# A change to a kernel

A Trainium2 kernel in Tile for eight cores. Each change is traced through the code before it is run; then its result is given, and at the end why.

## The inputs

From the reference program:

~~~python
kernel_name = 'mk_xattn_ffn_d1_seqx_r4_0d354f'
~~~

The reference program's inputs, by name, type and shape, before any split over the cores:

~~~text
x: bfloat16 [4, 512, 256]
ctx_1024: bfloat16 [4, 512, 256]
mask_Bx1x1xS2_ff0: bfloat16 [4, 1, 1, 512]
L0_xattn_W_Q: bfloat16 [16, 256, 64]
L0_xattn_W_K: bfloat16 [16, 256, 64]
L0_xattn_W_V: bfloat16 [16, 256, 64]
L0_xattn_W_O: bfloat16 [16, 64, 256]
L0_xattn_b_Q: bfloat16 [16, 64]
L0_xattn_b_K: bfloat16 [16, 64]
L0_xattn_b_V: bfloat16 [16, 64]
L0_xattn_b_O: bfloat16 [256]
L0_ffn_shared_w1: bfloat16 [512, 256]
L0_ffn_shared_w2: bfloat16 [256, 512]
L0_ffn_expert_w1: bfloat16 [8, 512, 256]
L0_ffn_expert_w2: bfloat16 [8, 256, 512]
L0_ffn_router_w: bfloat16 [8, 256]
L0_ffn_ln_gamma: bfloat16 [256]
L0_ffn_ln_beta: bfloat16 [256]
~~~

## The kernel

This version passes the check below. Lines that stand in the diff are not repeated here, as marked.

~~~python
# ... lines 1 to 7 stand in the diff
ALU = mybir.AluOpType
AX = mybir.AxisListType
ALL = ("core_a", "core_b", "hbm")
GROUPS = [list(range(8))]
# ... lines 12 to 18 stand in the diff
        "L0_ffn_shared_w1": (ALL, None),
        "L0_ffn_shared_w2": (ALL, None),
# ... lines 21 to 26 stand in the diff
    wq, wk, wv, wo = (ins["L0_xattn_W_" + c] for c in "QKVO")
    bq, bk, bv, bo = (ins["L0_xattn_b_" + c] for c in "QKVO")
    sw1, sw2 = ins["L0_ffn_shared_w1"], ins["L0_ffn_shared_w2"]
    ew1, ew2 = ins["L0_ffn_expert_w1"], ins["L0_ffn_expert_w2"]
    rw, gam, bet = ins["L0_ffn_router_w"], ins["L0_ffn_ln_gamma"], ins["L0_ffn_ln_beta"]
# ... lines 32 to 342 stand in the diff
~~~

## The check

Each version is built for the chip and then run in the instruction-level simulator with its race detector on. The run must end, and the outputs must be finite and agree with the reference within bounds. A version can fail by a data race, a semaphore race, a deadlock, NaN or inf, wrong values, a read of memory that it has not written, or a refusal by the build. The simulator fills memory that was never written with NaN and refuses most reads of bytes that still belong to an earlier tile. Tile gives a tile its slot at its first write; tiles of one tag take their slots in the order in which the code first writes them, while other ready work may be reordered; a deadlock over slots is found when the kernel is built.

## Change 1, to the kernel above

~~~diff
--- before.py
+++ after.py
@@ -1,7 +1,6 @@
 import concourse.bass as bass
 from concourse import mybir
 from concourse.masks import make_identity
-from concourse.kernels.custom_comms.mesh import tile_mesh_allgather_device
 F32 = mybir.dt.float32
 BF16 = mybir.dt.bfloat16
 ACT = mybir.ActivationFunctionType
@@ -12,7 +11,7 @@
 EPS = 1e-5
 SHIFT = 20.0
 def input_shard_spec():
-    return {
+    spec = {
         "x": (("core_a", "core_b"), None, None),
         "ctx_1024": (("core_a", "core_b"), None, None),
         "mask_Bx1x1xS2_ff0": (("core_a", "core_b"), None, None, None),
@@ -21,6 +20,11 @@
         "L0_ffn_expert_w1": (ALL, None, None),
         "L0_ffn_expert_w2": (ALL, None, None),
     }
+    for c in "QKVO":
+        spec["L0_xattn_W_" + c] = ("hbm", None, None)
+    for c in "QKV":
+        spec["L0_xattn_b_" + c] = ("hbm", None)
+    return spec
 def kernel(tc, ins, outs):
     nc = tc.nc
     x, ctx, amask = ins["x"], ins["ctx_1024"], ins["mask_Bx1x1xS2_ff0"]
@@ -32,311 +36,367 @@
     out = outs[0]
     V, S, T, G = nc.vector, nc.scalar, nc.tensor, nc.gpsimd
     par_sp = nc.sync.partition_id() % 2
-    par_g = nc.vector.partition_id() % 2
-    with (
-        tc.sbuf_pool(name="const", bufs=1) as cp,
-        tc.sbuf_pool(name="work", bufs=2) as wp,
-        tc.psum_pool(name="psw", bufs=2) as psw,
-        tc.psum_pool(name="pss", bufs=4) as pss,
-    ):
-        ctx_t = cp.tile([128, 4, 256], BF16, name="ctx_t")
-        nc.sync.dma_start(ctx_t[:], ctx[0].rearrange("(k p) m -> p k m", p=128))
-        wk_t = cp.tile([128, 2, 1024], BF16, name="wk_t")
-        for j in range(2):
-            nc.scalar.dma_start(wk_t[:, j, :].rearrange("p (h d) -> p h d", d=64), wk.rearrange("h (j p) d -> j p h d", j=2)[j])
-        x_t = cp.tile([128, 2, 256], BF16, name="x_t")
-        nc.sync.dma_start(
-            x_t[:].unsqueeze(2),
-            x[0].rearrange("(t p two) m -> p t two m", t=2, two=2)[:, :, bass.ds(par_sp, 1), :],
-        )
-        rows = cp.tile([48, 128], BF16, name="rows")
-        nc.sync.dma_start(rows[0:8, :], bq.rearrange("(c a) d -> c (a d)", a=2))
-        nc.sync.dma_start(rows[8:16, :], bk.rearrange("(c a) d -> c (a d)", a=2))
-        nc.sync.dma_start(rows[16:24, :], bv.rearrange("(c a) d -> c (a d)", a=2))
-        nc.sync.dma_start(rows[24:26, :], gam.rearrange("(c p) -> c p", p=128))
-        nc.sync.dma_start(rows[26:28, :], bet.rearrange("(c p) -> c p", p=128))
-        nc.sync.dma_start(rows[28:44, :], rw.rearrange("e (c p) -> (e c) p", p=128))
-        nc.sync.dma_start(rows[44:48, :], amask[0, 0].rearrange("a (c p) -> (a c) p", p=128))
-        wq_t = cp.tile([128, 2, 1024], BF16, name="wq_t")
-        for j in range(2):
-            nc.scalar.dma_start(wq_t[:, j, :].rearrange("p (h d) -> p h d", d=64), wq.rearrange("h (j p) d -> j p h d", j=2)[j])
-        wv_t = cp.tile([128, 2, 1024], BF16, name="wv_t")
-        for j in range(2):
-            nc.sync.dma_start(wv_t[:, j, :].rearrange("p (h d) -> p h d", d=64), wv.rearrange("h (j p) d -> j p h d", j=2)[j])
-        w1n = cp.tile([128, 4, 256], BF16, name="w1n")
-        nc.sync.dma_start(w1n[:], ew1[0].rearrange("(k p) m -> p k m", p=128))
-        w2n = cp.tile([128, 2, 512], BF16, name="w2n")
-        nc.sync.dma_start(w2n[:], ew2[0].rearrange("(k p) m -> p k m", p=128))
-        s1n = cp.tile([64, 256], BF16, name="s1n")
-        nc.sync.dma_start(s1n[:], sw1[:, :])
-        s2n = cp.tile([32, 512], BF16, name="s2n")
-        nc.sync.dma_start(s2n[:], sw2[:, :])
-        wo_t = cp.tile([128, 8, 256], BF16, name="wo_t")
-        nc.scalar.dma_start(wo_t[:], wo.rearrange("h d m -> (h d) m").rearrange("(c p) m -> p c m", p=128))
-        bo_t = cp.tile([128, 256], BF16, name="bo_t")
-        nc.sync.dma_start(bo_t[:], bo[:].unsqueeze(0).to_broadcast([128, 256]))
-        ident = cp.tile([128, 128], BF16, name="ident")
-        make_identity(nc, ident[:])
-        m2 = cp.tile([128, 64, 2], BF16, name="m2")
-        G.memset(m2[:], 1.0)
-        G.affine_select(
-            out=m2[:], in_=m2[:], compare_op=ALU.is_ge, fill=0.0, base=0,
-            pattern=[[2, 64], [1, 2]], channel_multiplier=-1,
-        )
-        msk = cp.tile([128, 64], BF16, name="msk")
-        V.tensor_copy(msk[:].unsqueeze(2), m2[:, :, bass.ds(par_g, 1)])
-        desc = cp.tile([128, 8], F32, name="desc")
-        G.iota(desc[:], pattern=[[-1, 8]], base=8, channel_multiplier=0, allow_small_or_imprecise_dtypes=True)
-        mhalf = cp.tile([128, 2], F32, name="mhalf")
-        G.memset(mhalf[:], -0.5)
-        nshift = cp.tile([128, 1], F32, name="nshift")
-        G.memset(nshift[:], -SHIFT)
-        S.preload_act_table(ACT.Exp)
-        rps = pss.tile([128, 48], BF16, tag="s", name="rps")
-        T.transpose(rps[:], rows[:], ident[0:48, 0:48])
-        vec = cp.tile([128, 48], F32, name="vec")
-        V.tensor_copy(vec[:], rps[:])
-        rwT = cp.tile([128, 16], BF16, name="rwT")
-        V.tensor_copy(rwT[:], rps[:, 28:44])
-        em = cp.tile([128, 4], F32, name="em")
-        S.activation(em[:], vec[:, 44:48], ACT.Exp)
-        cT = cp.tile([128, 2, 512], BF16, name="cT")
-        for j in range(2):
-            ps = pss.tile([128, 512], BF16, tag="s", name="ps_c")
+    pid_v = nc.vector.partition_id()
+    par_v = pid_v % 2
+    peer_v = nc.s_assert_within(pid_v + 1 - 2 * par_v, 0, 7)
+    cp_cm = tc.sbuf_pool(name="const", bufs=1)
+    wp_cm = tc.sbuf_pool(name="work", bufs=2)
+    psw_cm = tc.psum_pool(name="psw", bufs=2)
+    pss_cm = tc.psum_pool(name="pss", bufs=4)
+    with cp_cm as cp, wp_cm as wp, psw_cm as psw, pss_cm as pss:
+        wall = cp.tile([128, 8, 2048], BF16, name="wall")
+        wsh1 = cp.tile([128, 2, 512], BF16, name="wsh1")
+        wsh2 = cp.tile([128, 4, 256], BF16, name="wsh2")
+        recv = cp.tile([128, 8, 512], BF16, name="recv")
+        every = [cp.tile([128, 8, 256], BF16, name=f"every{t}") for t in range(2)]
+        with tc.collective(
+            replica_groups=GROUPS,
+            shared_outs=[wall[:], wsh1[:], wsh2[:], recv[:], every[0][:], every[1][:]],
+            sems=4,
+        ) as cc:
+            s_w, s_x, s_y0, s_y1 = cc.sems
+            ctx_t = cp.tile([128, 4, 256], BF16, name="ctx_t")
+            nc.sync.dma_start(ctx_t[:], ctx[0].rearrange("(k p) m -> p k m", p=128))
+            wk_t = cp.tile([128, 2, 512], BF16, name="wk_t")
+            wq_t = cp.tile([128, 2, 512], BF16, name="wq_t")
+            wv_t = cp.tile([128, 2, 512], BF16, name="wv_t")
+            def load_w(dst, src):
+                for j in range(2):
+                    nc.scalar.dma_start(
+                        dst[:, j, :].rearrange("p (h d) -> p h d", d=64),
+                        src.rearrange("h (j p) d -> j p h d", j=2)[j],
+                    )
+            load_w(wk_t, wk)
+            rows = cp.tile([34, 128], BF16, name="rows")
+            nc.sync.dma_start(rows[0:4, :], bk.rearrange("(c a) d -> c (a d)", a=2))
+            nc.sync.dma_start(rows[4:8, :], bq.rearrange("(c a) d -> c (a d)", a=2))
+            x_t = cp.tile([128, 2, 2, 256], BF16, name="x_t")
+            xv = x[0].rearrange("(t p two) m -> p t two m", t=2, two=2)
+            nc.sync.dma_start(x_t[:, 0].unsqueeze(2), xv[:, :, bass.ds(1 - par_sp, 1), :])
+            nc.sync.dma_start(x_t[:, 1].unsqueeze(2), xv[:, :, bass.ds(par_sp, 1), :])
+            nc.sync.dma_start(rows[8:12, :], amask[0, 0].rearrange("a (c p) -> (a c) p", p=128))
+            nc.sync.dma_start(rows[12:16, :], bv.rearrange("(c a) d -> c (a d)", a=2))
+            load_w(wq_t, wq)
+            load_w(wv_t, wv)
+            w1n = cp.tile([128, 4, 256], BF16, name="w1n")
+            nc.sync.dma_start(w1n[:], ew1[0].rearrange("(k p) m -> p k m", p=128))
+            w2n = cp.tile([128, 2, 512], BF16, name="w2n")
+            nc.sync.dma_start(w2n[:], ew2[0].rearrange("(k p) m -> p k m", p=128))
+            s1n = cp.tile([64, 256], BF16, name="s1n")
+            nc.sync.dma_start(s1n[:], sw1[:, :])
+            s2n = cp.tile([32, 512], BF16, name="s2n")
+            nc.sync.dma_start(s2n[:], sw2[:, :])
+            wo_t = cp.tile([128, 4, 256], BF16, name="wo_t")
+            nc.sync.dma_start(wo_t[:], wo.rearrange("h d m -> (h d) m").rearrange("(c p) m -> p c m", p=128))
+            bo_t = cp.tile([128, 256], BF16, name="bo_t")
+            nc.sync.dma_start(bo_t[:], bo[:].unsqueeze(0).to_broadcast([128, 256]))
+            rows2 = cp.tile([20, 128], BF16, name="rows2")
+            nc.sync.dma_start(rows2[0:2, :], gam.rearrange("(c p) -> c p", p=128))
+            nc.sync.dma_start(rows2[2:4, :], bet.rearrange("(c p) -> c p", p=128))
+            nc.sync.dma_start(rows2[4:20, :], rw.rearrange("e (c p) -> (e c) p", p=128))
+            ident = cp.tile([128, 128], BF16, name="ident")
+            make_identity(nc, ident[:])
+            mhalf = cp.tile([128, 4], F32, name="mhalf")
+            G.memset(mhalf[:], -0.5)
+            nshift = cp.tile([128, 1], F32, name="nshift")
+            G.memset(nshift[:], -SHIFT)
+            m2 = cp.tile([128, 64, 2], BF16, name="m2")
+            G.memset(m2[:], 1.0)
+            G.affine_select(
+                out=m2[:], in_=m2[:], compare_op=ALU.is_ge, fill=0.0, base=0,
+                pattern=[[2, 64], [1, 2]], channel_multiplier=-1,
+            )
+            desc = cp.tile([128, 8], F32, name="desc")
+            G.iota(desc[:], pattern=[[-1, 8]], base=8, channel_multiplier=0, allow_small_or_imprecise_dtypes=True)
+            pT0 = [cp.tile([128, 4, 256], BF16, name=f"pT0{i}") for i in range(2)]
+            pT1 = [cp.tile([128, 4, 512], BF16, name=f"pT1{i}") for i in range(2)]
+            for p in pT0 + pT1:
+                G.memset(p[:, :, 0:64], 0.0)
+            S.preload_act_table(ACT.Exp)
+            cT = cp.tile([128, 2, 512], BF16, name="cT")
+            for j in range(2):
+                ps = pss.tile([128, 512], BF16, tag="s", name="ps_c")
+                for k in range(4):
+                    T.transpose(ps[:, k * 128:(k + 1) * 128], ctx_t[:, k, j * 128:(j + 1) * 128], ident[:])
+                (V.tensor_copy if j == 0 else S.copy)(cT[:, j, :], ps[:])
+            vec = cp.tile([128, 16], F32, name="vec")
+            rps = pss.tile([128, 16], BF16, tag="s", name="rps")
+            T.transpose(rps[:], rows[0:16, :], ident[0:16, 0:16])
+            V.tensor_copy(vec[:], rps[:])
+            em = cp.tile([128, 4], F32, name="em")
+            S.activation(em[:], vec[:, 8:12], ACT.Exp)
+            KT = cp.tile([128, 4, 512], BF16, name="KT")
+            QT = cp.tile([128, 4, 512], BF16, name="QT")
+            Va = cp.tile([128, 4, 8, 65], BF16, name="Va")
             for k in range(4):
-                T.transpose(ps[:, k * 128:(k + 1) * 128], ctx_t[:, k, j * 128:(j + 1) * 128], ident[:])
-            (V.tensor_copy if j == 0 else S.copy)(cT[:, j, :], ps[:])
-        def ln_stats(src, mean, r, double):
-            st = wp.tile([128, 2, 6], F32, name="st")
-            mv = wp.tile([128, 2, 2], F32, name="mv")
-            for t in range(2):
-                V.bn_stats(st[:, t, :], src[:, t, :])
-                V.bn_aggr(mv[:, t, :], st[:, t, :])
-            V.tensor_copy(mean[:], mv[:, :, 0])
-            ve = wp.tile([128, 2], F32, name="ve")
-            if double:
-                V.tensor_scalar(ve[:], mv[:, :, 1], 1.0 + EPS, EPS * EPS, op0=ALU.mult, op1=ALU.add)
-            else:
-                V.tensor_scalar(ve[:], mv[:, :, 1], EPS, None, op0=ALU.add)
-            G.tensor_tensor(r[:], ve[:], mhalf[:], op=ALU.pow)
-        mean1 = cp.tile([128, 2], F32, name="mean1")
-        r1 = cp.tile([128, 2], F32, name="r1")
-        ln_stats(x_t, mean1, r1, False)
-        xn = cp.tile([128, 2, 256], BF16, name="xn")
-        for t in range(2):
-            V.tensor_scalar(xn[:, t, :], x_t[:, t, :], mean1[:, t:t + 1], r1[:, t:t + 1], op0=ALU.subtract, op1=ALU.mult)
-        xT = cp.tile([128, 2, 256], BF16, name="xT")
-        ps = pss.tile([128, 512], BF16, tag="s", name="ps_x")
-        for j in range(2):
-            for t in range(2):
-                T.transpose(ps[:, j * 256 + t * 128: j * 256 + (t + 1) * 128], xn[:, t, j * 128:(j + 1) * 128], ident[:])
-        V.tensor_copy(xT[:].rearrange("p j q -> p (j q)"), ps[:])
-        xb = cp.tile([128, 2, 256], F32, name="xb")
-        for t in range(2):
-            G.tensor_tensor(xb[:, t, :], x_t[:, t, :], bo_t[:], op=ALU.add)
-        KT = cp.tile([128, 8, 512], BF16, name="KT")
-        QT = cp.tile([128, 8, 256], BF16, name="QT")
-        Va = cp.tile([128, 4, 16, 65], BF16, name="Va")
-        def kproj(c2):
-            ps = psw.tile([128, 2, 512], F32, tag="w", name="ps_k")
-            for i in range(2):
-                c = 2 * c2 + i
-                for j in range(2):
-                    T.matmul(ps[:, i, :], wk_t[:, j, 128 * c:128 * c + 128], cT[:, j, :], start=(j == 0), stop=(j == 1))
-            for i in range(2):
-                c = 2 * c2 + i
-                if i == 0:
-                    V.tensor_scalar(KT[:, c, :], ps[:, i, :], vec[:, 8 + c:9 + c], None, op0=ALU.add)
+                G.tensor_copy(Va[:, k, :, 64:65].rearrange("p h o -> p (h o)"), em[:, k:k + 1].to_broadcast([128, 8]))
+            def proj(dst, w, rhs, vcol, c2):
+                ps = psw.tile([128, 2, 512], F32, tag="w", name="ps_p")
+                for i in range(2):
+                    c = 2 * c2 + i
+                    for j in range(2):
+                        T.matmul(ps[:, i, :], w[:, j, 128 * c:128 * c + 128], rhs[:, j, :], start=(j == 0), stop=(j == 1))
+                    if i == 0:
+                        V.tensor_scalar(dst[:, c, :], ps[:, i, :], vec[:, vcol + c:vcol + c + 1], None, op0=ALU.add)
+                    else:
+                        S.activation(dst[:, c, :], ps[:, i, :], ACT.Identity, bias=vec[:, vcol + c:vcol + c + 1])
+            for c2 in range(2):
+                proj(KT, wk_t, cT, 0, c2)
+            def rstd(dst, ve):
+                G.tensor_tensor(dst, ve, mhalf[:, 0:ve.shape[1]], op=ALU.pow)
+            st1 = cp.tile([128, 4, 6], F32, name="st1")
+            mv1 = cp.tile([128, 4, 2], F32, name="mv1")
+            ve1 = cp.tile([128, 4], F32, name="ve1")
+            r1 = cp.tile([128, 4], F32, name="r1")
+            xn = cp.tile([128, 4, 256], BF16, name="xn")
+            xT = cp.tile([128, 2, 512], BF16, name="xT")
+            for i in range(4):
+                V.bn_stats(st1[:, i, :], x_t[:, i // 2, i % 2, :])
+                V.bn_aggr(mv1[:, i, :], st1[:, i, :])
+            V.tensor_scalar(ve1[:], mv1[:, :, 1], EPS, None, op0=ALU.add)
+            rstd(r1[:], ve1[:])
+            for i in range(4):
+                V.tensor_scalar(xn[:, i, :], x_t[:, i // 2, i % 2, :], mv1[:, i, 0:1], r1[:, i:i + 1], op0=ALU.subtract, op1=ALU.mult)
+            for j in range(2):
+                ps = pss.tile([128, 512], BF16, tag="s", name="ps_x")
+                for i in range(4):
+                    T.transpose(ps[:, i * 128:(i + 1) * 128], xn[:, i, j * 128:(j + 1) * 128], ident[:])
+                (V.tensor_copy if j == 0 else S.copy)(xT[:, j, :], ps[:])
+            for c2 in range(2):
+                proj(QT, wq_t, xT, 4, c2)
+            for k2 in range(2):
+                ps = psw.tile([128, 2, 512], F32, tag="w", name="ps_v")
+                for i in range(2):
+                    k = 2 * k2 + i
+                    for j in range(2):
+                        T.matmul(ps[:, i, :], cT[:, j, k * 128:(k + 1) * 128], wv_t[:, j, :], start=(j == 0), stop=(j == 1))
+                    src = ps[:, i, :].rearrange("p (h d) -> p h d", d=64)
+                    if i == 0:
+                        S.activation(Va[:, k, :, 0:64], src, ACT.Copy, scale=em[:, k:k + 1])
+                    else:
+                        V.tensor_scalar(Va[:, k, :, 0:64], src, em[:, k:k + 1], None, op0=ALU.mult)
+            snd = cp.tile([128, 2304], BF16, name="snd")
+            junk = cp.tile([128, 512], BF16, name="junk")
+            def quant(src, rows_, n, w, name, on_act):
+                sc = cp.tile([128, n], F32, name=name + "sc")
+                hs = cp.tile([128, 2, n], F32, name=name + "hs")
+                if on_act:
+                    for i in range(n):
+                        S.activation(junk[0:rows_, 0:w], src[:, i, :], ACT.Abs, accum_out=sc[0:rows_, i:i + 1])
                 else:
-                    S.activation(KT[:, c, :], ps[:, i, :], ACT.Identity, bias=vec[:, 8 + c:9 + c])
-        def qproj(c4):
-            ps = psw.tile([128, 4, 256], F32, tag="w", name="ps_q")
-            for i in range(4):
-                c = 4 * c4 + i
-                for j in range(2):
-                    T.matmul(ps[:, i, :], wq_t[:, j, 128 * c:128 * c + 128], xT[:, j, :], start=(j == 0), stop=(j == 1))
-            for i in range(4):
-                c = 4 * c4 + i
-                V.tensor_scalar(QT[:, c, :], ps[:, i, :], vec[:, c:c + 1], None, op0=ALU.add)
-        def vproj(k):
-            ps = psw.tile([128, 2, 512], F32, tag="w", name="ps_v")
-            for g in range(2):
-                for j in range(2):
-                    T.matmul(ps[:, g, :], cT[:, j, k * 128:(k + 1) * 128], wv_t[:, j, 512 * g:512 * g + 512], start=(j == 0), stop=(j == 1))
-            src = ps[:].rearrange("p g (h d) -> p (g h) d", d=64)
-            if k % 2 == 0:
-                S.activation(Va[:, k, :, 0:64], src, ACT.Copy, scale=em[:, k:k + 1])
-            else:
-                V.tensor_scalar(Va[:, k, :, 0:64], src, em[:, k:k + 1], None, op0=ALU.mult)
-        for k in range(4):
-            G.tensor_copy(Va[:, k, :, 64:65].rearrange("p h o -> p (h o)"), em[:, k:k + 1].to_broadcast([128, 16]))
-        for c2 in range(4):
-            kproj(c2)
-        for c4 in range(2):
-            qproj(c4)
-        for k in range(4):
-            vproj(k)
-        snd = cp.tile([128, 2304], BF16, name="snd")
-        def quant(src, rows_, n, w, name):
-            sc = wp.tile([128, n], F32, name=name + "sc")
-            V.tensor_reduce(sc[0:rows_], src, axis=AX.X, op=ALU.add, apply_absolute_value=True)
-            hs = wp.tile([128, n], F32, name=name + "hs")
-            nh = wp.tile([128, n], F32, name=name + "nh")
-            V.tensor_scalar(sc[0:rows_], sc[0:rows_], 1.0 / w, 1e-5, op0=ALU.mult, op1=ALU.max)
-            V.tensor_scalar(hs[0:rows_], sc[0:rows_], 0.5, None, op0=ALU.mult)
-            V.tensor_scalar(nh[0:rows_], sc[0:rows_], -0.5, None, op0=ALU.mult)
-            a = wp.tile([128, n, w], BF16, name=name + "a")
-            b = wp.tile([128, n, w], BF16, name=name + "b")
-            for i in range(n):
-                V.tensor_scalar(a[0:rows_, i, :], src[:, i, :], hs[0:rows_, i:i + 1], sc[0:rows_, i:i + 1], op0=ALU.is_gt, op1=ALU.mult)
-                V.tensor_scalar(b[0:rows_, i, :], src[:, i, :], nh[0:rows_, i:i + 1], sc[0:rows_, i:i + 1], op0=ALU.is_lt, op1=ALU.mult)
-            V.tensor_tensor(a[0:rows_], a[0:rows_], b[0:rows_], op=ALU.subtract)
-            return a
-        q1 = quant(w1n[:], 128, 4, 256, "q1")
-        ps = pss.tile([128, 1024], BF16, tag="s", name="ps_w1")
-        for d in range(2):
-            for f in range(4):
-                T.transpose(ps[:, d * 512 + f * 128: d * 512 + (f + 1) * 128], q1[:, f, d * 128:(d + 1) * 128], ident[:])
-        V.tensor_copy(snd[:, 0:1024], ps[:])
-        q2 = quant(w2n[:], 128, 2, 512, "q2")
-        ps = pss.tile([128, 1024], BF16, tag="s", name="ps_w2")
-        for f in range(4):
-            for d in range(2):
-                T.transpose(ps[:, f * 256 + d * 128: f * 256 + (d + 1) * 128], q2[:, d, f * 128:(f + 1) * 128], ident[:])
-        V.tensor_copy(snd[:, 1024:2048], ps[:])
-        p1 = quant(s1n[:].unsqueeze(1), 64, 1, 256, "p1")
-        p2 = quant(s2n[:].unsqueeze(1), 32, 1, 512, "p2")
-        ps = pss.tile([128, 256], BF16, tag="s", name="ps_sh")
-        for d in range(2):
-            T.transpose(ps[:, d * 64:(d + 1) * 64], p1[0:64, 0, d * 128:(d + 1) * 128], ident[0:64, 0:64])
-        for f in range(4):
-            T.transpose(ps[:, 128 + f * 32: 128 + (f + 1) * 32], p2[0:32, 0, f * 128:(f + 1) * 128], ident[0:32, 0:32])
-        V.tensor_copy(snd[:, 2048:2304], ps[:])
-        wall = cp.tile([128, 8, 2048], BF16, name="wall")
-        wsh1 = cp.tile([128, 2, 8, 64], BF16, name="wsh1")
-        wsh2 = cp.tile([128, 4, 8, 32], BF16, name="wsh2")
-        tile_mesh_allgather_device(tc, wsh1[:].rearrange("p d r f -> p d (r f)"), snd[:, 2048:2176].rearrange("p (d f) -> p d f", d=2), "R p d f -> S p d (R f)", replica_groups=GROUPS)
-        tile_mesh_allgather_device(tc, wsh2[:].rearrange("p d r f -> p d (r f)"), snd[:, 2176:2304].rearrange("p (d f) -> p d f", d=4), "R p d f -> S p d (R f)", replica_groups=GROUPS)
-        tile_mesh_allgather_device(tc, wall[:], snd[:, 0:2048], "R p f -> S p R f", replica_groups=GROUPS)
-        z = cp.tile([128, 2, 16, 64], BF16, name="z")
-        lsum = cp.tile([128, 2, 16], F32, name="lsum")
-        def attend(quad):
-            pT = wp.tile([128, 4, 640], BF16, name="pT")
-            lo = psw.tile([128, 2, 512], F32, tag="w", name="ps_lo")
-            for pr in range(2):
-                c = 2 * quad + pr
-                ps = psw.tile([128, 2, 512], F32, tag="w", name="ps_s")
-                for k, o, n in ((0, 0, 256), (1, 256, 192), (3, 448, 64), (2, None, 128)):
-                    for a in range(2):
-                        dst = ps[:, a, o:o + n] if o is not None else lo[:, a, pr * 128:(pr + 1) * 128]
-                        T.matmul(dst, KT[64 * a:64 * a + 64, c, k * 128:(k + 1) * 128], QT[64 * a:64 * a + 64, c, 256 - n:256], start=True, stop=True)
-                S.activation(pT[:, 2 * pr:2 * pr + 2, 0:512], ps[:], ACT.Exp, bias=nshift[:, 0:1], scale=0.125)
-            S.activation(
-                pT[:, :, 512:640].rearrange("p (r a) q -> p a r q", a=2),
-                lo[:, :, 0:256].rearrange("p a (r q) -> p a r q", r=2),
-                ACT.Exp, bias=nshift[:, 0:1], scale=0.125,
-            )
-            for o in (0, 256, 448, 512):
-                G.tensor_tensor(
-                    pT[:, :, o:o + 64], pT[:, :, o:o + 64],
-                    msk[:].unsqueeze(1).to_broadcast([128, 4, 64]), op=ALU.mult,
-                )
-            for t in range(2):
+                    V.tensor_reduce(sc[0:rows_], src, axis=AX.X, op=ALU.add, apply_absolute_value=True)
+                V.tensor_scalar(sc[0:rows_], sc[0:rows_], 1.0 / w, 1e-5, op0=ALU.mult, op1=ALU.max)
+                V.tensor_scalar(hs[0:rows_, 0], sc[0:rows_], 0.5, None, op0=ALU.mult)
+                V.tensor_scalar(hs[0:rows_, 1], sc[0:rows_], -0.5, None, op0=ALU.mult)
+                a = cp.tile([128, n, w], BF16, name=name + "a")
+                b = cp.tile([128, n, w], BF16, name=name + "b")
+                for i in range(n):
+                    V.tensor_scalar(a[0:rows_, i, :], src[:, i, :], hs[0:rows_, 0, i:i + 1], sc[0:rows_, i:i + 1], op0=ALU.is_gt, op1=ALU.mult)
+                    V.tensor_scalar(b[0:rows_, i, :], src[:, i, :], hs[0:rows_, 1, i:i + 1], sc[0:rows_, i:i + 1], op0=ALU.is_lt, op1=ALU.mult)
+                    (G if n > 1 else V).tensor_tensor(a[0:rows_, i, :], a[0:rows_, i, :], b[0:rows_, i, :], op=ALU.subtract)
+                return a
+            q1 = quant(w1n[:], 128, 4, 256, "q1", True)
+            q2 = quant(w2n[:], 128, 2, 512, "q2", True)
+            p1 = quant(s1n[:].unsqueeze(1), 64, 1, 256, "p1", False)
+            p2 = quant(s2n[:].unsqueeze(1), 32, 1, 512, "p2", False)
+            def quant_t():
+                ps = pss.tile([128, 1024], BF16, tag="s", name="ps_w1")
+                for d in range(2):
+                    for f in range(4):
+                        T.transpose(ps[:, d * 512 + f * 128: d * 512 + (f + 1) * 128], q1[:, f, d * 128:(d + 1) * 128], ident[:])
+                V.tensor_copy(snd[:, 0:1024], ps[:])
+                ps = pss.tile([128, 1024], BF16, tag="s", name="ps_w2")
+                for f in range(4):
+                    for d in range(2):
+                        T.transpose(ps[:, f * 256 + d * 128: f * 256 + (d + 1) * 128], q2[:, d, f * 128:(f + 1) * 128], ident[:])
+                V.tensor_copy(snd[:, 1024:2048], ps[:])
+                ps = pss.tile([128, 256], BF16, tag="s", name="ps_sh")
+                for d in range(2):
+                    T.transpose(ps[:, d * 64:(d + 1) * 64], p1[0:64, 0, d * 128:(d + 1) * 128], ident[0:64, 0:64])
+                for f in range(4):
+                    T.transpose(ps[:, 128 + f * 32: 128 + (f + 1) * 32], p2[0:32, 0, f * 128:(f + 1) * 128], ident[0:32, 0:32])
+                V.tensor_copy(snd[:, 2048:2304], ps[:])
+                inc = cc.remote_dma_broadcast_einops(
+                    wsh1[:], snd[:, 2048:2176].rearrange("p (d f) -> p d f", d=2), remote_sem=s_w, repeat="R p d f -> S p d (R f)")
+                inc += cc.remote_dma_broadcast_einops(
+                    wsh2[:], snd[:, 2176:2304].rearrange("p (d f) -> p d f", d=4), remote_sem=s_w, repeat="R p d f -> S p d (R f)")
+                inc += cc.remote_dma_broadcast_einops(wall[:], snd[:, 0:2048], remote_sem=s_w, repeat="R p f -> S p R f")
+                cc.wait_inc(s_w, inc, acquire=[wall[:], wsh1[:], wsh2[:]])
+            msk = cp.tile([128, 2, 64], BF16, name="msk")
+            V.tensor_copy(msk[:, 0, :].unsqueeze(2), m2[:, :, bass.ds(1 - par_v, 1)])
+            V.tensor_copy(msk[:, 1, :].unsqueeze(2), m2[:, :, bass.ds(par_v, 1)])
+            z = cp.tile([128, 2, 2, 8, 64], BF16, name="z")
+            rl = cp.tile([128, 2, 2, 8], F32, name="rl")
+            KB = (((1, 64, 64), (0, 128, 128)), ((3, 64, 64), (2, 128, 128), (1, 256, 128), (0, 384, 128)))
+            def scores(s, t, q, pT):
+                if t == 0:
+                    ps = psw.tile([128, 2, 512], F32, tag="w", name="ps_s")
+                for pr in range(2):
+                    c = 2 * q + pr
+                    if t == 1:
+                        ps = psw.tile([128, 2, 512], F32, tag="w", name="ps_s")
+                    base = 192 * pr if t == 0 else 0
+                    q1_ = 256 * s + 128 * (t + 1)
+                    for k, o, n in KB[t]:
+                        for a in range(2):
+                            T.matmul(
+                                ps[:, a, base + o - 64:base + o - 64 + n],
+                                KT[64 * a:64 * a + 64, c, k * 128:(k + 1) * 128],
+                                QT[64 * a:64 * a + 64, c, q1_ - n:q1_], start=True, stop=True)
+                    if t == 1:
+                        S.activation(pT[:, 2 * pr:2 * pr + 2, 64:512], ps[:, :, 0:448], ACT.Exp, bias=nshift[:, 0:1], scale=0.125)
+                if t == 0:
+                    S.activation(
+                        pT[:, :, 64:256].rearrange("p (r a) q -> p a r q", a=2),
+                        ps[:, :, 0:384].rearrange("p a (r q) -> p a r q", r=2),
+                        ACT.Exp, bias=nshift[:, 0:1], scale=0.125)
+                pv = pT[:, :, 64:192].rearrange("p h (b q) -> p h b q", b=2)
+                V.tensor_tensor(pv, pv, msk[:, s, :].unsqueeze(1).unsqueeze(1).to_broadcast([128, 4, 2, 64]), op=ALU.mult)
+            def values(s, t, q, pT):
                 po = pss.tile([128, 4, 65], F32, tag="s", name="ps_o")
                 for i in range(4):
-                    h = 4 * quad + i
-                    if t == 0:
-                        blocks = ((0, 0, 128, 0), (1, 256, 64, 64))
-                    else:
-                        blocks = ((0, 128, 128, 0), (1, 320, 128, 0), (2, 512, 128, 0), (3, 448, 64, 64))
-                    for bi, (k, o, m, po0) in enumerate(blocks):
-                        T.matmul(po[po0:po0 + m, i, :], pT[:, i, o:o + m], Va[:, k, h, :], start=(bi == 0), stop=(bi == len(blocks) - 1), skip_group_check=True)
-                V.tensor_copy(lsum[:, t, 4 * quad:4 * quad + 4], po[:, :, 64])
-                rl = wp.tile([128, 4], F32, name="rl")
-                V.reciprocal(rl[:], lsum[:, t, 4 * quad:4 * quad + 4])
-                V.tensor_tensor(z[:, t, 4 * quad:4 * quad + 4, :], po[:, :, 0:64], rl[:].unsqueeze(2).to_broadcast([128, 4, 64]), op=ALU.mult)
-        for quad in range(4):
-            attend(quad)
-        zT = cp.tile([128, 8, 256], BF16, name="zT")
-        x1 = cp.tile([128, 2, 256], F32, name="x1")
-        for g in range(2):
-            ps = pss.tile([128, 4, 256], BF16, tag="s", name="ps_z")
-            for i in range(4):
-                c = 4 * g + i
-                for t in range(2):
-                    T.transpose(ps[:, i, t * 128:(t + 1) * 128], z[:, t, 2 * c:2 * c + 2, :], ident[:])
-            for i in range(4):
-                c = 4 * g + i
-                V.tensor_scalar(zT[:, c, :], ps[:, i, :], vec[:, 16 + c:17 + c], None, op0=ALU.add)
-        for t in range(2):
-            po = pss.tile([128, 256], F32, tag="s", name="ps_wo")
-            for c in range(8):
-                T.matmul(po[:], zT[:, c, t * 128:(t + 1) * 128], wo_t[:, c, :], start=(c == 0), stop=(c == 7))
-            V.tensor_tensor(x1[:, t, :], po[:], xb[:, t, :], op=ALU.add)
-        mean2 = cp.tile([128, 2], F32, name="mean2")
-        r2 = cp.tile([128, 2], F32, name="r2")
-        ln_stats(x1, mean2, r2, True)
-        hn = cp.tile([128, 2, 256], BF16, name="hn")
-        for t in range(2):
-            V.tensor_scalar(hn[:, t, :], x1[:, t, :], mean2[:, t:t + 1], r2[:, t:t + 1], op0=ALU.subtract, op1=ALU.mult)
-        ps = pss.tile([128, 2, 256], BF16, tag="s", name="ps_h")
-        for d in range(2):
-            for t in range(2):
-                T.transpose(ps[:, d, t * 128:(t + 1) * 128], hn[:, t, d * 128:(d + 1) * 128], ident[:])
-        hT = cp.tile([128, 2, 256], BF16, name="hT")
-        for d in range(2):
-            V.tensor_scalar(hT[:, d, :], ps[:, d, :], vec[:, 24 + d:25 + d], vec[:, 26 + d:27 + d], op0=ALU.mult, op1=ALU.add)
-        pl = pss.tile([128, 2, 8], F32, tag="s", name="ps_l")
-        for t in range(2):
-            for d in range(2):
-                T.matmul(pl[:, t, :], hT[:, d, t * 128:(t + 1) * 128], rwT[:, bass.ds(d, 8, 2)], start=(d == 0), stop=(d == 1))
-        nmx = cp.tile([128, 2], F32, name="nmx")
-        lg = cp.tile([128, 2, 8], F32, name="lg")
-        V.tensor_copy(lg[:], pl[:])
-        V.tensor_reduce(nmx[:], lg[:], axis=AX.X, op=ALU.max, negate=True)
-        ex = cp.tile([128, 2, 8], F32, name="ex")
-        sm = cp.tile([128, 2], F32, name="sm")
-        oh = cp.tile([128, 2, 8], F32, name="oh")
-        mo = cp.tile([128, 2], F32, name="mo")
-        gate = cp.tile([128, 2, 8], F32, name="gate")
-        for t in range(2):
-            S.activation(ex[:, t, :], lg[:, t, :], ACT.Exp, bias=nmx[:, t:t + 1], accum_out=sm[:, t:t + 1])
-        V.reciprocal(sm[:], sm[:])
-        for t in range(2):
-            V.tensor_scalar(oh[:, t, :], lg[:, t, :], nmx[:, t:t + 1], None, op0=ALU.add)
-        V.scalar_tensor_tensor(oh[:], oh[:], 0.0, desc[:].unsqueeze(1).to_broadcast([128, 2, 8]), op0=ALU.is_ge, op1=ALU.mult)
-        V.tensor_reduce(mo[:], oh[:], axis=AX.X, op=ALU.max)
-        for t in range(2):
-            V.tensor_scalar(gate[:, t, :], oh[:, t, :], mo[:, t:t + 1], sm[:, t:t + 1], op0=ALU.is_equal, op1=ALU.mult)
-        every = cp.tile([128, 2, 8, 256], BF16, name="every")
-        yb = cp.tile([128, 2, 256], BF16, name="yb")
-        for t in range(2):
-            hq = [hT[:, d, t * 128:(t + 1) * 128] for d in range(2)]
-            for e in range(9):
+                    for bi, (k, o, n) in enumerate(KB[t]):
+                        o = o + n - 128
+                        T.matmul(po[:, i, :], pT[:, i, o:o + 128], Va[:, k, 4 * q + i, :], start=(bi == 0), stop=(bi == len(KB[t]) - 1))
+                r = rl[:, s, t, 4 * q:4 * q + 4]
+                V.reciprocal(r, po[:, :, 64])
+                V.tensor_tensor(z[:, s, t, 4 * q:4 * q + 4, :], po[:, :, 0:64], r.unsqueeze(2).to_broadcast([128, 4, 64]), op=ALU.mult)
+            zT = cp.tile([128, 2, 2, 4, 128], BF16, name="zT")
+            bvo = cp.tile([128, 256], F32, name="bvo")
+            xb = cp.tile([128, 2, 256], F32, name="xb")
+            spart = cp.tile([128, 2, 256], BF16, name="spart")
+            x1 = cp.tile([128, 2, 256], F32, name="x1")
+            def out_proj(s, t):
+                ps = pss.tile([128, 4, 128], BF16, tag="s", name="ps_z")
+                for c in range(4):
+                    T.transpose(ps[:, c, :], z[:, s, t, 2 * c:2 * c + 2, :], ident[:])
+                V.tensor_copy(zT[:, s, t], ps[:])
+                po = pss.tile([128, 256], F32, tag="s", name="ps_wo")
+                for c in range(4):
+                    T.matmul(po[:], zT[:, s, t, c, :], wo_t[:, c, :], start=(c == 0), stop=(c == 3))
+                if s == 0:
+                    V.tensor_tensor(spart[:, t, :], po[:], bvo[:], op=ALU.add)
+                else:
+                    V.tensor_tensor(x1[:, t, :], po[:], xb[:, t, :], op=ALU.add)
+            vec2 = cp.tile([128, 4], F32, name="vec2")
+            rwT = cp.tile([128, 16], BF16, name="rwT")
+            hT = cp.tile([128, 2, 2, 128], BF16, name="hT")
+            gate = cp.tile([128, 2, 8], F32, name="gate")
+            def ffn_in(t):
+                st = wp.tile([128, 6], F32, name="st")
+                mv = wp.tile([128, 2], F32, name="mv")
+                ve = wp.tile([128, 1], F32, name="ve")
+                r2 = wp.tile([128, 1], F32, name="r2")
+                V.bn_stats(st[:], x1[:, t, :])
+                V.bn_aggr(mv[:], st[:])
+                V.tensor_scalar(ve[:], mv[:, 1:2], 1.0 + EPS, EPS * EPS, op0=ALU.mult, op1=ALU.add)
+                rstd(r2[:], ve[:])
+                hn = wp.tile([128, 256], BF16, name="hn")
+                V.tensor_scalar(hn[:], x1[:, t, :], mv[:, 0:1], r2[:, 0:1], op0=ALU.subtract, op1=ALU.mult)
+                ps = pss.tile([128, 2, 128], BF16, tag="s", name="ps_h")
+                for d in range(2):
+                    T.transpose(ps[:, d, :], hn[:, d * 128:(d + 1) * 128], ident[:])
+                for d in range(2):
+                    V.tensor_scalar(hT[:, t, d, :], ps[:, d, :], vec2[:, d:d + 1], vec2[:, 2 + d:3 + d], op0=ALU.mult, op1=ALU.add)
+            def route(t):
+                pl = pss.tile([128, 8], F32, tag="s", name="ps_l")
+                for d in range(2):
+                    T.matmul(pl[:], hT[:, t, d, :], rwT[:, bass.ds(d, 8, 2)], start=(d == 0), stop=(d == 1))
+                mx = wp.tile([128, 1], F32, name="mx")
+                dl = wp.tile([128, 8], F32, name="dl")
+                th = wp.tile([128, 8], F32, name="th")
+                sm = wp.tile([128, 1], F32, name="sm")
+                oh = wp.tile([128, 8], F32, name="oh")
+                mo = wp.tile([128, 1], F32, name="mo")
+                V.tensor_reduce(mx[:], pl[:], axis=AX.X, op=ALU.max)
+                V.tensor_scalar(dl[:], pl[:], mx[:, 0:1], None, op0=ALU.subtract)
+                S.activation(th[:], dl[:], ACT.Tanh, scale=0.5)
+                V.tensor_scalar(th[:], th[:], -0.5, 0.5, op0=ALU.mult, op1=ALU.add)
+                V.reciprocal(th[:], th[:])
+                V.tensor_reduce(sm[:], th[:], axis=AX.X, op=ALU.add)
+                V.tensor_scalar(sm[:], sm[:], -8.0, None, op0=ALU.add)
+                V.reciprocal(sm[:], sm[:])
+                V.scalar_tensor_tensor(oh[:], dl[:], 0.0, desc[:], op0=ALU.is_ge, op1=ALU.mult)
+                V.tensor_reduce(mo[:], oh[:], axis=AX.X, op=ALU.max)
+                V.tensor_scalar(oh[:], oh[:], mo[:, 0:1], None, op0=ALU.is_equal)
+                V.tensor_scalar(gate[:, t, :], oh[:], sm[:, 0:1], None, op0=ALU.mult)
+            units = [(s, t, q) for s in range(2) for t in range(2) for q in range(2)]
+            bufs = {}
+            cnt = [0, 0]
+            def start(u):
+                s, t, q = units[u]
+                pT = (pT0, pT1)[t][cnt[t] % 2]
+                cnt[t] += 1
+                bufs[u] = pT
+                scores(s, t, q, pT)
+            start(0)
+            for u, (s, t, q) in enumerate(units):
+                if u + 1 < 8:
+                    start(u + 1)
+                values(s, t, q, bufs[u])
+                if u == 1:
+                    quant_t()
+                if u == 2:
+                    bvb = cp.tile([128, 4, 128], BF16, name="bvb")
+                    for c in range(4):
+                        G.tensor_copy(bvb[:, c, :], vec[:, 12 + c:13 + c].to_broadcast([128, 128]))
+                    po = pss.tile([128, 256], F32, tag="s", name="ps_bv")
+                    for c in range(4):
+                        T.matmul(po[:], bvb[:, c, :], wo_t[:, c, :], start=(c == 0), stop=(c == 3))
+                    V.tensor_copy(bvo[:], po[:])
+                    rps = pss.tile([128, 20], BF16, tag="s", name="rps2")
+                    T.transpose(rps[:], rows2[0:20, :], ident[0:20, 0:20])
+                    V.tensor_copy(vec2[:], rps[:, 0:4])
+                    V.tensor_copy(rwT[:], rps[:, 4:20])
+                    bb = cp.tile([128, 256], F32, name="bb")
+                    G.tensor_tensor(bb[:], bo_t[:], bvo[:], op=ALU.add)
+                    for tt in range(2):
+                        G.tensor_tensor(xb[:, tt, :], x_t[:, 1, tt, :], bb[:], op=ALU.add)
+                if q == 1:
+                    out_proj(s, t)
+                if u == 3:
+                    inc = cc.remote_dma_broadcast_einops(recv[:], spart[:].rearrange("p t m -> p (t m)"), remote_sem=s_x, repeat="R p f -> S p R f")
+                    cc.wait_inc(s_x, inc, acquire=[recv[:]])
+                if s == 1 and q == 1:
+                    V.tensor_tensor(x1[:, t, :], x1[:, t, :], recv[:, bass.ds(peer_v, 1), t * 256:(t + 1) * 256].rearrange("p o m -> p (o m)"), op=ALU.add)
+                    if t == 1:
+                        S.preload_act_table(ACT.Silu)
+                    ffn_in(t)
+                    route(t)
+            yb = cp.tile([128, 2, 256], BF16, name="yb")
+            def up(t, e):
                 ph = psw.tile([128, 4, 128], F32, tag="w", name="ps_h1")
                 for f in range(4):
                     for d in range(2):
                         if e == 0:
-                            w = wsh1[:, d, 2 * f:2 * f + 2, :]
+                            w = wsh1[:, d, f * 128:(f + 1) * 128]
                         else:
                             w = wall[:, e - 1, d * 512 + f * 128: d * 512 + (f + 1) * 128]
-                        T.matmul(ph[:, f, :], w, hq[d], start=(d == 0), stop=(d == 1))
+                        T.matmul(ph[:, f, :], w, hT[:, t, d, :], start=(d == 0), stop=(d == 1))
                 h1 = wp.tile([128, 4, 128], BF16, name="h1", bufs=3)
                 S.activation(h1[:], ph[:], ACT.Silu)
+                return h1
+            def down(t, e, h1):
                 po = pss.tile([128, 256], F32, tag="s", name="ps_eo")
                 for f in range(4):
-                    if e == 0:
-                        w = wsh2[:, f]
-                    else:
-                        w = wall[:, e - 1, 1024 + f * 256: 1024 + (f + 1) * 256]
+                    w = wsh2[:, f, :] if e == 0 else wall[:, e - 1, 1024 + f * 256: 1024 + (f + 1) * 256]
                     T.matmul(po[:], h1[:, f, :], w, start=(f == 0), stop=(f == 3))
                 if e == 0:
                     V.tensor_tensor(x1[:, t, :], po[:], x1[:, t, :], op=ALU.add)
                 else:
                     dst = yb if e == 8 else x1
                     V.scalar_tensor_tensor(dst[:, t, :], po[:], gate[:, t, e - 1:e], x1[:, t, :], op0=ALU.mult, op1=ALU.add)
-            tile_mesh_allgather_device(tc, every[:, t], yb[:, t, :], "R p f -> S p R f", replica_groups=GROUPS)
-            nc.sync.dma_start(
-                out.rearrange("b (t p two) m -> t p b two m", t=2, two=2)[t],
-                every[:, t].rearrange("p (b two) m -> p b two m", two=2),
-            )
+            steps = [(t, e) for t in range(2) for e in range(9)]
+            h1 = up(*steps[0])
+            for i, (t, e) in enumerate(steps):
+                nxt = up(*steps[i + 1]) if i + 1 < len(steps) else None
+                down(t, e, h1)
+                h1 = nxt
+                if e == 8:
+                    sem = (s_y0, s_y1)[t]
+                    inc = cc.remote_dma_broadcast_einops(every[t][:], yb[:, t, :], remote_sem=sem, repeat="R p f -> S p R f")
+                    cc.wait_inc(sem, inc, acquire=[every[t][:]])
+                    nc.sync.dma_start(
+                        out.rearrange("b (t p two) m -> t p b two m", t=2, two=2)[t],
+                        every[t][:].rearrange("p (b two) m -> p b two m", two=2),
+                    )
~~~

### Trace

1. The diff, hunk by hunk.
 - Import: `tile_mesh_allgather_device` goes.
 - `input_shard_spec`: W_Q, W_K, W_V, W_O and b_Q, b_K, b_V become split over "hbm".
 - Vector registers: `par_v` and `peer_v`.
 - Shared buffers `wall`, `wsh1`, `wsh2`, `recv`, `every[0..1]`, with semaphores `s_w`, `s_x`, `s_y0`, `s_y1`.
 - Loads: weights of half width, `rows` cut to 16 used rows, `x_t` for both parities, `rows2`.
 - Constants: `mhalf`, `m2`, and zeroed strips in `pT0` and `pT1`.
 - Projections `proj`, first normalisation over 4 row groups, `Va` for 8 heads.
 - `quant` on three engines; `quant_t` sends over `s_w`.
 - `scores` and `values` with table `KB`; PSUM tags "w" and "s".
 - `out_proj`, `ffn_in`, `route`; tiles `bvo`, `xb`, `spart`, `x1`.
 - The loop over `units`, which calls these out of definition order.
 - `up` and `down` in a pipelined expert loop; two final broadcasts.

2. Sharding and shapes. Sixteen heads over "hbm" leave 8 per core. `bk.rearrange("(c a) d -> c (a d)", a=2)` then gives 4 rows, matching `rows[0:4, :]`; bq takes 4:8, the mask 8:12, bv 12:16. `T.transpose(rps[:], rows[0:16, :], ident[0:16, 0:16])` reads only these 16 rows, although the tile has 34. `proj(KT, ..., 0, c2)` uses vec columns 0..3 and QT uses 4..7, which are bk and bq. `em` reads 8:12, the mask. The columns agree.

3. PSUM budget. `psw` has 2 slots of [128,2,512] fp32, two banks each, so 4 banks. `psc` is not a name here; `pss` has 4 slots of one bank. The widest "s" tile is [128,1024] bf16, 2048 bytes, exactly one bank. The total is 8 banks, which is what the Trainium skill's PSUM page gives per partition.

4. Does `values` read unwritten columns of `pT`? For t=0, `KB` is (1,64,64),(0,128,128), and the read offset is `o + n - 128`: 0 and 128. Columns 0:64 come from `G.memset(p[:, :, 0:64], 0.0)`; 64:256 come from the Exp activation. For t=1 the reads start at 0, 128, 256, 384 and end at 512; the Exp writes 64:512. Every byte is covered.

5. Do the score columns and mask agree? For t=0 and pr=1, base is 192, so k=1 lands at 192..255 and k=0 at 256..383, and the activation reads 0:384. For s=1, t=1, k=3, `q1_` is 512 and n is 64, so queries 448..511 of QT. The diagonal blocks sit at pT columns 64:128 and 128:192 in both cases, and `pv` masks exactly 64:192. `msk[:, 0]` uses the peer parity, as `x_t[:, 0]` does. This agrees.

6. Row tiles in one bank? `KT[64 * a:64 * a + 64, ...]` writes `ps[:, a, ...]`, and each a occupies its own 2 KiB bank. The Trainium skill's PSUM page warns of two row tiles in one bank; here they never share one. In `values`, the four groups of `po` are run one after another, so a later start clears bits of groups already complete. Closed.

7. New cross-iteration values in the `units` loop. `units` runs (0,0,0), (0,0,1), (0,1,0), (0,1,1), (1,0,0), (1,0,1), (1,1,0), (1,1,1) for u = 0..7.
 - u=0: `start(1)`, `values(0,0,0)`; q is 0, so no projection.
 - u=1: `start(2)`, `values(0,0,1)`, `quant_t()`, then `if q == 1: out_proj(s, t)` with s=0, t=0.
 - u=2: `values(0,1,0)`, then the block that builds `bvb`, `po`, `bvo`, `vec2`, `rwT`, `bb`, `xb`.
 - u=3: `out_proj(0,1)`, then the `spart` broadcast.

8. What does `out_proj(0, 0)` at u=1 read? It transposes `z`, written by `values` at u=0 and u=1; it uses `wo_t`, loaded by DMA. Then, since s is 0, it issues `V.tensor_tensor(spart[:, t, :], po[:], bvo[:], op=ALU.add)`. Who writes `bvo` first?

9. Names with `bvo`: `bvo = cp.tile([128, 256], F32, name="bvo")` only declares it. Its single write is `V.tensor_copy(bvo[:], po[:])` under `if u == 2:`. No memset or load targets it. Python traces u=1 completely before u=2, so the read at u=1 precedes the write in program order. The dependency tracker can make the later write wait for the earlier read (WAR), never the read for the write. Reordering of ready work therefore cannot turn this into a valid read. The tile has bufs=1 and an own name, so no earlier contents stand in for it; its slot is not even given until the write at u=2. The read at u=1 meets 1024 bytes per partition that nobody wrote.

10. `out_proj(0,1)` at u=3 reads `bvo` after u=2, which is fine. `xb` is written at u=2 and first read at u=5; `vec2` and `rwT` are first read at u=5 in `ffn_in` and `route`. Only the t=0 peer part is early.

11. Remaining places. `recv` is acquired by `cc.wait_inc(s_x, inc, ...)` at u=3, ahead of the read at u=5. Each collective semaphore has its own group of increments: `s_w` gathers three broadcasts into one wait, `s_x`, `s_y0`, `s_y1` one each. In `route`, 0.5 - 0.5·tanh(d/2) inverted is 1 + e^d, and subtracting 8 leaves the sum of e^d; at d=0 the term is 2, so no zero divide. `down` for e=0 updates `x1` before e=1 reads it, since the calls run in order.

12. Weighing. Shapes, masks, banks and semaphores hold as traced. One fault is certain on every schedule: the add into `spart[:, 0, :]` reads `bvo` one unit before its only write. It would show as a read of never-written memory; if it got through, the NaN fill would travel through `spart` to the peer. The expected first failure is the unwritten read itself.

Verdict before the run: it reads memory that it has not written, or goes out of bounds (chance of passing: 3 in 100).

### Result

The version read memory that it had not written, or went out of bounds.

~~~text
concourse.bass_interp.WorkerFailure: Worker process crashed during simulation: 1 (exit code 1), 2 (exit code 1), 3 (exit code 1), 4 (exit code 1), 5 (exit code 1), 6 (exit code 1), 7 (exit code 1), 8 (exit code 1)
Worker 1 raised RuntimeError: Attempt to read data for sbuf tensor bvo_368 (id: 68) accessed memory that's uninitialized
(The other workers' errors are in this exception's `raised`, and on stderr.)
~~~

## Why change 1 failed

Another version passed the same check. Against the failing version:

~~~diff
--- before.py
+++ after.py
@@ -336,7 +336,7 @@
                 values(s, t, q, bufs[u])
                 if u == 1:
                     quant_t()
-                if u == 2:
+                if u == 0:
                     bvb = cp.tile([128, 4, 128], BF16, name="bvb")
                     for c in range(4):
                         G.tensor_copy(bvb[:, c, :], vec[:, 12 + c:13 + c].to_broadcast([128, 128]))
~~~

The message names `bvo`, as uninitialized when read. Its tile is only declared before the loop, by `bvo = cp.tile([128, 256], F32, name="bvo")`. The single write, `V.tensor_copy(bvo[:], po[:])`, stands under `if u == 2:`. The first read is in `out_proj`: `V.tensor_tensor(spart[:, t, :], po[:], bvo[:], op=ALU.add)` for `s == 0`. The calls follow `if q == 1: out_proj(s, t)`. In `units` the first tuple with q = 1 is u = 1, (0, 0, 1). So the code traces the read at u = 1 and the write at u = 2. Tracked dependencies follow program order: the later write can be held behind the read, but nothing can put the read behind it. The reported read is therefore `out_proj(0, 0)`.

The passing version changes the guard to `if u == 0:`, so the block is traced before u = 1 and the add gains a real read-after-write dependency. This cures the fault; it does not silence the check. The deciding rule, that every byte of a Vector engine operand such as `bvo` is written earlier in program order than its first read, follows from the check; the code shows it broken for `bvo`, and the message confirms it. A chip would be harmed too (not run): the add would put whatever bytes lay there into `spart[:, 0, :]`, which is broadcast into `recv` and added to the peer's `x1`.

The trace in hindsight. The forecast was right. Steps 8 and 9 decided it: they follow `out_proj(0, 0)` at u=1 to the only write of `bvo` at u=2. The recount holds: 256 fp32 values are 1024 bytes per partition, the first q = 1 is u = 1, and `xb`, `vec2` and `rwT` are first read at u = 5. The passing version differs only in that guard, so the doubts closed in steps 4 to 6 and 11, about `pT` columns, masks, banks and semaphores, also came through the simulator; that settles nothing for a chip.

To carry over. When one-off setup is moved under a loop guard such as `if u == 2:`, list the iterations at which each helper reading its results is called, and check that the guarded write is traced before the first of them.
